# A change to a kernel

A Trainium2 kernel in raw Bass. Each change is traced through the code before it is run; then its result is given, and at the end why.

## The inputs

The reference program's inputs, by name, type and shape:

~~~text
x: float32 [2, 512, 128]
ctx_1024: float32 [2, 154, 128]
mask_BxS2_bk0: bool [2, 154]
mask_BxS_ik0: int32 [2, 512]
L0_xattn_Wq: float32 [32, 128]
L0_xattn_bq: float32 [32]
L0_xattn_Wk: float32 [32, 128]
L0_xattn_bk: float32 [32]
L0_xattn_Wo: float32 [128, 1024]
L0_xattn_bo: float32 [128]
L0_ffn_ln1_w: float32 [128]
L0_ffn_ln1_b: float32 [128]
L0_ffn_ln2_w: float32 [128]
L0_ffn_ln2_b: float32 [128]
L0_ffn_conv_w: float32 [128, 1, 3]
L0_ffn_attn_w: float32 [128, 384]
L0_ffn_proj_w: float32 [128, 128]
L0_ffn_router_w: float32 [128, 4]
L0_ffn_expert_wv: float32 [4, 128, 1024]
L0_ffn_expert_proj: float32 [4, 512, 128]
L1_xattn_Wq: float32 [128, 1024]
L1_xattn_Wkv: float32 [128, 2048]
L1_xattn_Wout: float32 [1024, 128]
L1_xattn_bout: float32 [128]
L1_ffn_Win: float32 [128, 64]
L1_ffn_bin_: float32 [64]
L1_ffn_W1: float32 [64, 16]
L1_ffn_b1: float32 [64, 16]
L1_ffn_W2: float32 [64, 16]
L1_ffn_b2: float32 [64]
L1_ffn_Wout: float32 [64, 128]
L1_ffn_bout: float32 [128]
~~~

## The kernel

This version passes the check below. Parts that the changes do not touch are left out, as marked.

~~~python
from contextlib import ExitStack
import numpy as np
import concourse.bass as bass
from concourse import mybir
F32 = mybir.dt.float32
BF16 = mybir.dt.bfloat16
I32 = mybir.dt.int32
U8 = mybir.dt.uint8
ALU = mybir.AluOpType
ACT = mybir.ActivationFunctionType
AX = mybir.AxisListType
P = 128
B, T, D = 2, 512, 128
QT = T // P
NT = B * QT
KEYS = 154
# ... lines 17 to 19 left out
HB, HDB = 16, 8
# ... lines 21 to 23 left out
UW = GH * KEYS
BLK = GH + GH // 4
E, FF = 4, 512
FC = FF // P
# ... lines 28 to 34 left out
M1 = 64
ROWS = 96
SPLIT = 9 * HDB
SHIFT = SPLIT + 3
HG = 4
# ... lines 40 to 42 left out
R_BO, R_BOUT1, R_BOUT2, R_RANK, R_N = 0, 1, 2, 3, 4
class Own:
    def __init__(self, eng, sem):
        self.eng, self.sem, self.n = eng, sem, 0
# ... lines 47 to 49 left out
    def wait(self):
        self.eng.wait_ge(self.sem, self.n)
class Carve:
    def __init__(self, tensor):
        self.t, self.at = tensor, 0
# ... lines 55 to 58 left out
    def bf16(self, cols, rows=P):
        return self.f32(cols // 2, rows).bitcast(BF16)
def program(nc, t_in, out):
    ctx = ExitStack()
    with ctx:
        def sb(name, shape, dt=F32):
            return ctx.enter_context(nc.sbuf_tensor(name, shape, dt))
        def sem(name):
            return ctx.enter_context(nc.semaphore(name))
        X = sb("X", [P, NT, D])
        U = sb("U", [P, NT, D])
        XN = sb("XN", [P, NT, D])
        XT = sb("XT", [P, B, T])
# ... lines 72 to 74 left out
        rowv = sb("rowv", [P, R_N, D])
# ... lines 76 to 89 left out
        umax = sb("umax", [P, 2, GH])
# ... lines 91 to 98 stand in the diff
        chosen = sb("chosen", [P, B, QT + 1, E], BF16)
# ... lines 100 to 116 left out
        rwc = sb("rwc", [P, E])
        lbias = sb("lbias", [P, E])
        ln2b = sb("ln2b", [P, P])
        b2r = sb("b2r", [M1, P])
        wout2 = sb("wout2", [P, D])
        WW = sb("WW", [P, GH, D])
        win2 = sb("win2", [P, P])
        cbias = sb("cbias", [P, D])
        aqkv = sb("aqkv", [P, 5, P])
        projw = sb("projw", [P, D])
# ... lines 127 to 139 left out
        vaug = c.f32(B * QT * HB * 32).rearrange("p (b t h m) -> p b t h m", b=B, t=QT, h=HB)
# ... lines 141 to 147 stand in the diff
        PN = [c.f32(BLK * P) for _ in range(2)]
        PT = [c.f32(BLK * P).rearrange("p (n q) -> p n q", n=BLK) for _ in range(2)]
# ... lines 150 to 154 left out
        at = c.at
# ... lines 156 to 165 left out
        ks, qs = [], []
# ... lines 167 to 177 stand in the diff
        c = Carve(big)
        wv = c.f32(E * 2 * FF).rearrange("p (e n) -> p e n", e=E)
        WS = c.f32(2 * 2 * FF).rearrange("p (r n) -> p r n", r=2)
        assert c.at <= HB * T - E * FC * D
        c.at = HB * T - E * FC * D
        pj = c.f32(E * FC * D).rearrange("p (e f d) -> p e f d", e=E, f=FC)
        c.at = HB * T
        sg = c.f32(2 * FF).rearrange("p (r f) -> p r f", r=2)
# ... lines 186 to 192 stand in the diff
        c = Carve(big)
        c.at = 3 * UW + 4 * BLK * P
# ... lines 195 to 198 left out
        PS = ctx.enter_context(nc.psum_tensor("PS", [P, 8, 512], F32))
# ... lines 200 to 203 left out
        F_QKV = (14,30)
# ... lines 205 to 211 stand in the diff
                    yield "k", c, 2
# ... lines 213 to 224 left out
        PREC = list(prec_jobs())
# ... lines 226 to 232 stand in the diff
        ld_x = [sem(f"ld_x{b}") for b in range(B)]
        ld_a, ld_wq, ld_wo, ld_mask, ld_vec, ld_cst, ld_rows, ld_c, ld_b, ld_moe, ld_d = (sem(n) for n in (
# ... lines 235 to 238 left out
        LNS = ("a", "u", "b", "m", "c", "d")
# ... lines 240 to 243 left out
        ln_T = {n: sem(f"ln_T_{n}") for n in LNS if n != "u"}
# ... lines 245 to 247 left out
        preC_mm, preC_act = sem("preC_mm"), sem("preC_act")
# ... lines 249 to 258 left out
        qkv_mm, qkv_read, v_ready, qk_ready, part_step = (sem(n) for n in (
            "qkv_mm", "qkv_read", "v_ready", "qk_ready", "part_step"))
        part_ready = [sem(f"part_ready{b}") for b in range(B)]
        scr_written = [sem(f"scr_written{b}") for b in range(B)]
        stack_ready = [[sem(f"stack_ready{b}_{g}") for g in range(HB // HG)] for b in range(B)]
# ... lines 264 to 272 stand in the diff
        logit_mm, routed = sem("logit_mm"), sem("routed")
        chosen_ready, rank_mm, placed = sem("chosen_ready"), sem("rank_mm"), sem("placed")
        slots_zeroed = sem("slots_zeroed")
        scattered = [sem(f"scattered{b}") for b in range(B)]
        slots_loaded = [[sem(f"slots_loaded{b}_{part}") for part in range(2)] for b in range(B)]
# ... lines 278 to 282 left out
        w_ready, rw2_ready, rw2_mm, rwc_ready = sem("w_ready"), sem("rw2_ready"), sem("rw2_mm"), sem("rwc_ready")
        cb_mm, cb_ready, b2_ready, inner_ready, ww_ready = (sem(n) for n in (
# ... lines 285 to 291 left out
        LN_BANK = 7
        R_AT, R_COLS = 64, (QT + 1) * E
        Q4_BANK = (2, 7)
        LN_B_BANK = (3, LN_BANK)
# ... lines 296 to 307 left out
        J_EARLY1 = 6
# ... lines 309 to 341 stand in the diff
        @block.sync
        def _(sp):
# ... lines 344 to 367 left out
            for b in range(B):
                sp.dma_start(scr_x[b].rearrange("(s p) d -> p s d", p=P),
                             zrow[:].unsqueeze(1).to_broadcast([P, SLOTS, D])).then_inc(slots_zeroed, 16)
            for j in range(2):
                sp.dma_start(win2[:, 64 * j:64 * j + 64], i["D_Win"]).then_inc(ld_d, 16)
                sp.dma_start(wout2[64 * j:64 * j + 64, :], i["D_Wout"]).then_inc(ld_d, 16)
            sp.wait_ge(tile_mm["A"], NT)
            sp.wait_ge(onesb_ready, 1)
# ... lines 376 to 381 stand in the diff
                    sp.dma_start(scr_qk[b, 1].rearrange("(x y d) h t -> y (d h) x t", x=3, y=3)[a],
# ... lines 383 to 402 stand in the diff
                    sp.wait_ge(slot_turned, len(SLOT_PARTS) * b)
                for part, (lo, hi) in enumerate(SLOT_PARTS):
# ... lines 405 to 408 left out
            for k, ((lo, hi), _) in enumerate(PIECES):
                sp.wait_ge(ffn_added, k + 1)
                sp.dma_start(out.rearrange("b (t p) d -> p (b t) d", p=P)[:, lo:hi, :], X[:, lo:hi, :]).then_inc(stored, 16)
            sp.wait_ge(stored, 16 * len(PIECES))
        @block.gpsimd
        def _(pool):
# ... lines 415 to 457 left out
# ... lines 458 to 463 stand in the diff
            pool.wait_ge(scr_written[0], 16 * 6)
            pool.tensor_copy(P3[:, :, 0, :], qk).then_inc(part_ready[1], 1)
            pool.wait_ge(part_ready[1], 1)
# ... lines 467 to 475 stand in the diff
# ... lines 476 to 478 left out
            def gather(b, tiles=range(QT)):
                pool.wait_ge(slots_stored[b], 16)
                for t in tiles:
                    pool.indirect_dma_start(XN[:, QT * b + t, :], None, scr_y[b],
# ... lines 483 to 492 stand in the diff
                for n in range(QT * b, QT * b + QT):
                    pool.tensor_scalar(XN[:, n, :], U[:, n, :], mv[:, n, 0:1], rstd[:, n:n + 1],
                                       ALU.subtract, ALU.mult).then_inc(ln_norm["m"], 1)
# ... lines 496 to 501 stand in the diff
# ... lines 502 to 517 left out
        def _(dve):
# ... lines 519 to 690 left out
# ... lines 691 to 746 stand in the diff
                own(dve.tensor_tensor(X[:, s, :], X[:, s, :], U[:, s, :], ALU.add))
                own.wait()
            def weigh_router():
# ... lines 750 to 752 left out
                dve.tensor_scalar(rw2[:], rw[:], vec[:, V_LN2W:V_LN2W + 1], None, ALU.mult).then_inc(rw2_ready, 1)
                dve.tensor_scalar(ln2b[:], ones[:], vec[:, V_LN2B:V_LN2B + 1], None, ALU.mult).then_inc(rw2_ready, 1)
            def centre_router():
                dve.wait_ge(rw2_mm, 1)
                dve.wait_ge(rw2_ready, 2)
                dve.scalar_tensor_tensor(rwc[:], PS[:, LN_BANK, 0:E], -1.0 / D, rw2[:], ALU.mult, ALU.add).then_inc(rwc_ready, 1)
                dve.tensor_copy(lbias[:], PS[:, LN_BANK, E:2 * E]).then_inc(rwc_ready, 1)
# ... lines 760 to 766 stand in the diff
                own(dve.tensor_tensor(lg[:, 0, s], lg[:, 3, s], lbias[:].unsqueeze(1).to_broadcast([P, QT, E]), ALU.add))
                own.wait()
                own(dve.tensor_reduce(mx[:, 0, s], lg[:, 0, s], AX.X, ALU.max))
                own.wait()
                own(dve.tensor_tensor(lg[:, 1, s], lg[:, 0, s], mx[:, 0, s].unsqueeze(2).to_broadcast([P, QT, E]), ALU.is_equal))
                own.wait()
                own(dve.tensor_tensor(lg[:, 2, s], lg[:, 1, s],
                                      rowv[:, R_RANK, 0:QT * E].rearrange("p (n e) -> p n e", e=E), ALU.mult))
                own.wait()
                own(dve.tensor_reduce(mx[:, 1, s], lg[:, 2, s], AX.X, ALU.max))
                own.wait()
                dve.wait_ge(zeroed, Z_ALL)
                dve.tensor_tensor(chosen[:, b, 0:QT], lg[:, 2, s], mx[:, 1, s].unsqueeze(2).to_broadcast([P, QT, E]),
# ... lines 780 to 786 stand in the diff
                                             ALU.is_lt, ALU.mult))
                own.wait()
                own(dve.tensor_reduce(place[:], sums[:], AX.X, ALU.add))
                own.wait()
                own(dve.scalar_tensor_tensor(rank[:, 0], place[:, 0:E].unsqueeze(1).to_broadcast([P, QT, E]), float(P), R[:, 0:QT, :],
                                             ALU.mult, ALU.add))
                own(dve.tensor_tensor(past[:], place[:, E:2 * E - 1].unsqueeze(1).to_broadcast([P, SLOTS, E - 1]),
                                      slotk[:], ALU.is_le))
                own.wait()
                own(dve.tensor_tensor(rank[:, 1], rank[:, 0], chosen[:, b, 0:QT], ALU.mult))
                own(dve.tensor_tensor(past[:], past[:], slotw[:], ALU.mult))
                own.wait()
                own(dve.tensor_reduce(posf[:], rank[:, 1], AX.X, ALU.add))
                own(dve.tensor_reduce(slot_ef[:], past[:].rearrange("p s e -> p (s e)"), AX.X, ALU.add))
# ... lines 801 to 813 stand in the diff
            def gates(n):
# ... lines 815 to 818 left out
                dve.tensor_tensor(G[:, n % 2], sg[:, n % 2], PS[:, 2 * (n % 2) + 1, :], ALU.mult).then_inc(g_ready, 1)
# ... lines 820 to 823 left out
            def add_experts(b):
# ... lines 825 to 857 stand in the diff
# ... lines 858 to 935 left out
        def _(act):
            def copy(dst, src, scale=1.0):
                return act.activation(dst, src, ACT.Copy, scale=scale)
# ... lines 939 to 1014 left out
            units("A", {0: first_copies, 1: lambda: copy_A(4, len(PREA)),
                        NT: lambda: copy_C(0, F_UNIT[0]),
                        NT + 1: lambda: copy_C(F_UNIT[0], F_UNIT[1])})
            ln1 = (vec[:, V_LN1W:V_LN1W + 1], vec[:, V_LN1B:V_LN1B + 1])
# ... lines 1019 to 1036 stand in the diff
            ln2 = (vec[:, V_LN2W:V_LN2W + 1], vec[:, V_LN2B:V_LN2B + 1])
# ... lines 1038 to 1055 left out
            for n in range(B * 4 * QT * 2):
                s, pair = divmod(n, 2)
                w = T - P * (s % QT)
# ... lines 1059 to 1070 stand in the diff
                    act.wait_ge(ld_moe, 32)
                if pair and S_COPY <= s < S_COPY + 4:
# ... lines 1073 to 1124 left out
        def _(pe):
            def mm(o, lhsT, rhs, start=True, stop=True):
                return pe.matmul(o, lhsT, rhs, start=start, stop=stop)
            def hold_clock(bank, n):
                for _ in range(n):
                    mm(PS[:, bank, :].rearrange("p (a n) -> p a n", a=4), onesb[:],
                       onesb[:].unsqueeze(1).to_broadcast([P, 4, P]))
# ... lines 1132 to 1249 left out
            def fold_C(n0, n1):
# ... lines 1251 to 1253 left out
                for n in range(n0, n1):
                    kind, i, _ = PREC[n]
                    bank = fold_bank(n)
# ... lines 1257 to 1259 left out
                    if n == F_LATE:
                        pe.wait_ge(ln_T["b"], B)
# ... lines 1262 to 1269 stand in the diff
                        pe.wait_ge(preC_act, done[1 + PREC.index(("k", i // 2, 2))])
                    elif kind in ("vw", "vr"):
                        pe.wait_ge(preC_act, done[1 + PREC.index(("v", 2 * i[0] + 1, 1))])
# ... lines 1273 to 1320 left out
            def queries_keys(b):
# ... lines 1322 to 1326 left out
                for s in range(4):
                    mm(PS[:, 3 + s, :], aqkv[:, s, :], HC2[:, b, :]).then_inc(qkv_mm, 1)
# ... lines 1329 to 1334 left out
            fold_C(F_QKV[1], F_LATE)
# ... lines 1336 to 1382 stand in the diff
                if s < 16:
                    pe.wait_ge(st_masked, 2 * s + 2)
# ... lines 1385 to 1421 stand in the diff
                for qt in range(QT):
                    i = pe.transpose(PS[:, LN_BANK, qt * P:qt * P + P], yn[:, qt], ident)
                i.then_inc(yT_mm, 1)
# ... lines 1425 to 1431 stand in the diff
                mm(PS[:, LN_BANK, 0:E], ones[:], rw2[:])
# ... lines 1433 to 1438 stand in the diff
            def logits(b):
                pe.wait_ge(ln_T["m"], b + 1)
# ... lines 1441 to 1451 stand in the diff
                           start=False, stop=t == QT - 1)
                i.then_inc(rank_mm, 1)
            def turn_slots(b, part):
                lo, hi = SLOT_PARTS[part]
                pe.wait_ge(slots_loaded[b][part], 16)
# ... lines 1457 to 1462 stand in the diff
            slot_of = []
            def load_slots(b):
                pe.wait_ge(placed, b + 1)
                packed = pe.value_load(slot_e[0:1, b, 0:1], min_val=0, max_val=E ** SLOTS - 1)
                for t in range(SLOTS):
# ... lines 1468 to 1485 stand in the diff
                        i = mm(o, ks[b][:, h, kt * P:kt * P + P], qs[b][:, h, kt * P:T], stop=b == 0)
# ... lines 1487 to 1501 stand in the diff
                elif s == S_LN:
# ... lines 1503 to 1520 stand in the diff
# ... lines 1521 to 1676 left out
    t_in = {k[3:]: nc.dram_tensor(k, a.shape, mybir.dt.from_np(a.dtype), kind="ExternalInput").ap()
            for k, a in arrays.items()}
# ... lines 1679 to 1682 left out
~~~

## The check

Each version is built for the chip and then run in the instruction-level simulator with its race detector on. The run must end, and the outputs must be finite and agree with the reference within bounds. A version can fail by a data race, a semaphore race, a deadlock, NaN or inf, wrong values, a read of memory that it has not written, or a refusal by the build. The simulator fills memory that was never written with NaN and refuses most reads of bytes that still belong to an earlier tile.

## Change 1, to the kernel above

~~~diff
--- before.py
+++ after.py
@@ -91,8 +91,9 @@
         usum = sb("usum", [P, 3, GH])
         urec = sb("urec", [P, 3, GH])
         mB = sb("mB", [P, B, HB, QT])
-        nmf = sb("nmf", [HB * QT, 3, P])
-        nm3 = sb("nm3", [HB * QT, B, 3, P], BF16)
+        mp = sb("mp", [P, 2, 3, HG * QT], BF16)
+        mr = sb("mr", [P, HG * QT])
+        nm3 = sb("nm3", [3 * HG * QT, 2, P], BF16)
         rB = sb("rB", [P, 2, HB])
         lg = sb("lg", [P, 4, NT, E])
         mx = sb("mx", [P, 2, NT])
@@ -141,7 +142,7 @@
         yg = c.f32(4 * T).rearrange("p (g q) -> p g q", g=4)
         yn = c.f32(QT * D).rearrange("p (t d) -> p t d", t=QT)
         yT = c.f32(T).rearrange("p (t q) -> p t q", t=QT)
-        BIGW = 22000
+        BIGW = 22016
         big = sb("big", [P, BIGW])
         c = Carve(big)
         Pt = [c.f32(UW).rearrange("p (h k) -> p h k", h=GH) for _ in range(3)]
@@ -167,11 +168,11 @@
         for b in range(B):
             ks.append(c.bf16(HB * T, SHIFT).rearrange("p (h t) -> p h t", h=HB))
             qs.append(c.bf16(HB * T, SHIFT).rearrange("p (h t) -> p h t", h=HB))
+        P3 = c.bf16(2 * 3 * T).rearrange("p (s a t) -> p s a t", s=2, a=3)
         at = c.at
         qk = c.f32(2 * T).rearrange("p (s t) -> p s t", s=2)
         tsin = c.f32(2 * T).rearrange("p (s t) -> p s t", s=2)
-        P3 = c.bf16(2 * 3 * T).rearrange("p (s a t) -> p s a t", s=2, a=3)
-        assert c.at <= BIGW, c.at
+        assert c.at <= at + 4 * T
         c.at = at
         PTb = c.f32(8 * T).rearrange("p (n q) -> p n q", n=8)
         assert c.at <= BIGW, c.at
@@ -186,7 +187,7 @@
         G = c.f32(2 * FF).rearrange("p (r f) -> p r f", r=2)
         YS = c.f32(B * SLOTS * D).rearrange("p (b s d) -> p b s d", b=B, s=SLOTS)
         assert c.at <= 2 * HB * T
-        c.at = 2 * HB * T + 8 * T
+        c.at = 2 * HB * T
         XS = c.f32(SLOTS * D).rearrange("p (s d) -> p s d", s=SLOTS)
         assert c.at <= BIGW, c.at
         XST = [HC2[:].rearrange("p b t -> p (b t)"), HT[:].rearrange("p b t -> p (b t)")]
@@ -205,7 +206,6 @@
         F_LN = 26
         F_LATE = 32
         F_VALUES = 42
-        F_BETWEEN = 46
         def prec_jobs():
             for c in range(HC // 2 + 1):
                 if c < HC // 2:
@@ -226,7 +226,7 @@
         def fold_bank(n):
             if n < F_LATE:
                 return n % 3
-            return 6 + n % 2 if n < F_BETWEEN else 7 - n % 2
+            return 7 if n % 2 else 4
         for b in range(B):
             PREC.insert(F_QKV[b], ("xv", b, 1))
         N_PREC = sum(j[2] for j in PREC)
@@ -264,9 +264,8 @@
         ones_ready = sem("ones_ready")
         s_mm, s_max = sem("s_mm"), sem("s_max")
         s1_mm, s1_max = sem("s1_mm"), sem("s1_max")
-        m_turned = sem("m_turned")
-        m_part = [sem(f"m_part{b}") for b in range(B)]
-        m_ready = [sem(f"m_ready{b}") for b in range(B)]
+        m_part, m_turned, m_copied = sem("m_part"), sem("m_turned"), sem("m_copied")
+        m_ready = [sem(f"m_ready{r}") for r in range(2)]
         st_mm, st_exp, st_masked, av_step, yg_ready = sem("st_mm"), sem("st_exp"), sem("st_masked"), sem("av_step"), sem("yg_ready")
         y_turned, y_norm, yT_mm, yT_ready, proj_mm, attn_added = (sem(n) for n in (
             "y_turned", "y_norm", "yT_mm", "yT_ready", "proj_mm", "attn_added"))
@@ -309,33 +308,44 @@
         J_EARLY = 4
         J_LATE = 7
         J_DIRECT = 3
-        Y_BANK = (4, 5, 6, 4)
-        M_TURN = 32 + 1
-        M_MERGE = 32 + 6
-        S_MAX = (64 - M_MERGE) // 2
-        S_TAIL = 17
-        S_LN = 19
-        S_CB = 22
+        AV_BANK = 4
+        GROUP_BANK = ((7, 7, 7, 7), (6, 5, 6, 5))
+        LOGIT_BANK = (7, 6)
+        PROJ_BANK = (7, 5)
+        CB_AT, M_AT = P, 3 * P
+        M0 = 20
+        M_STEPS = 22
+        M_CHUNK = 2 * HG
+        N_CHUNK = B * HB // HG
+        M_CHUNK0 = 14
+        S_CHUNK = (None, 0, 3, 7, 11, 15, 20, 23)
+        S_SPLIT = {2: 2, 6: 3, 10: 4, 14: 5}
+        S_VAUG = 2
+        S_TAIL = 18
+        S_LN = 21
+        S_CB = 25
         S_RANK = 24
-        S_GROUP = (23, 26, 30)
         S_COPY = 27
         SLOT_PARTS = ((0, QT), (QT, SLOTS))
         N_ROUTE, N_LNC, N_UNIT = 1, SLOTS + 3, NS - 1
         U_LNC, U_LND = 2 * QT - 1, 2 * QT + 6
         PREA = [(kind, b, k) for b in range(B) for kind, k in (("vw", 0), ("vw", 1), ("vr", 0))]
-        def max_parts(m):
-            if m < M_MERGE:
-                return [((0, 1), 2 * (m % 3), s_mm, s_max, m + 1)]
-            k = 2 * (m - M_MERGE)
-            return [((j,), 5 + (k + j) % 3, s1_mm, s1_max, k + j + 1) for j in range(2)]
+        def first_bank(m):
+            return (0, 2, 5)[(m - M0) % 3]
+        RING = []
+        for m in range(M0, 64):
+            RING += [(m, (0, 1))] if m % QT < QT // 2 else [(m, (0,)), (m, (1,))]
+        assert len(RING) == 3 * M_STEPS
+        def ring_bank(k):
+            return 5 + k % 2
+        def ring_done(c):
+            return sum(m < M_CHUNK * (c + 1) for m, _ in RING)
         def y_bank(n):
             return 4 if n >= NS - 2 else 5 - n % 2
         def score_bank(st, u):
             return 5 if st == "C" and u == 0 else 0
         def slot_bank(b, part):
             return 6 if part else LN_BANK
-        def av_bank(b, g):
-            return 4 + g % 2 if b else 4
         ident = cst[:, 0, :]
         identb, mask_qk, mask_kq = cstb[:, 0, :], cstb[:, 1, :], cstb[:, 2, :]
         block = ctx.enter_context(nc.Block())
@@ -376,6 +386,12 @@
             for b in range(B):
                 sp.dma_start(ks[b][SPLIT:SHIFT].rearrange("r h t -> r (h t)").rearrange("r (n p) -> r n p", p=P),
                              onesb[0:3].unsqueeze(1).to_broadcast([3, HB * T // P, P])).then_inc(ones_ready, 16)
+            def store_maxima(c):
+                b, g = divmod(c, HB // HG)
+                sp.wait_ge(m_copied, c + 1)
+                for a in range(3):
+                    sp.dma_start(qs[b][SPLIT + a:SPLIT + a + 1, HG * g:HG * g + HG].rearrange("r h (t q) -> r (h t) q", q=P),
+                                 nm3[HG * QT * a:HG * QT * (a + 1), c % 2]).then_inc(m_ready[c % 2], 16)
             for b in range(B):
                 for a in range(3):
                     sp.wait_ge(part_ready[b], a + 1)
@@ -383,20 +399,17 @@
                                  P3[:, 1, a, :].unsqueeze(1).to_broadcast([P, 3, T])).then_inc(scr_written[b], 16)
                     sp.dma_start(scr_qk[b, 0].rearrange("(x y d) h t -> x (d h) y t", x=3, y=3)[a],
                                  P3[:, 0, a, :].unsqueeze(1).to_broadcast([P, 3, T])).then_inc(scr_written[b], 16)
+                if b:
+                    store_maxima(0)
                 sp.wait_ge(scr_written[b], 16 * 6)
                 for g in range(HB // HG):
                     hs = slice(HG * g, HG * g + HG)
                     sp.dma_start(ks[b][0:SPLIT, hs, :], scr_qk[b, 1, :, hs, :]).then_inc(stack_ready[b][g], 16)
                     sp.dma_start(qs[b][0:SPLIT, hs, :], scr_qk[b, 0, :, hs, :]).then_inc(stack_ready[b][g], 16)
-            for b in range(B):
-                sp.wait_ge(*((s1_mm, 2 * (64 - M_MERGE)) if b else (s_mm, 32)))
-                for a in range(3):
-                    sp.wait_ge(m_part[b], a + 1)
-                    sp.dma_start(qs[b][SPLIT + a:SPLIT + a + 1].rearrange("r h (t q) -> r (h t) q", q=P),
-                                 nm3[:, b, a]).then_inc(m_ready[b], 16)
-            sp.wait_ge(st_mm, 32)
-            sp.dma_start(wv, i["wv"].rearrange("e p n -> p e n")).then_inc(ld_moe, 16)
-            sp.dma_start(pj, i["pj"].rearrange("e (f p) d -> p e f d", p=P)).then_inc(ld_moe, 16)
+                    if b and g == 0:
+                        store_maxima(1)
+            for c in range(2, N_CHUNK):
+                store_maxima(c)
             for b in range(B):
                 sp.wait_ge(scattered[b], 16 * QT)
                 if b:
@@ -458,6 +471,22 @@
             ln_rsqrt("u", (1,))
             pool.wait_ge(tile_mm["A"], NT)
             ln_rsqrt("b", (1,))
+            def split_maxima(c):
+                b, g = divmod(c, HB // HG)
+                m = mB[:, b, HG * g:HG * g + HG, :].rearrange("p h t -> p (h t)")
+                pool.wait_ge(s_max, min(M_CHUNK * (c + 1), M0))
+                if c >= 2:
+                    pool.wait_ge(s1_max, ring_done(c))
+                    pool.wait_ge(m_turned, c - 1)
+                if c:
+                    pool.wait_ge(m_part, 3 * c)
+                pool.tensor_copy(mp[:, c % 2, 0], m).then_inc(m_part, 1)
+                pool.wait_ge(m_part, 3 * c + 1)
+                pool.tensor_tensor(mr[:], m, mp[:, c % 2, 0], ALU.subtract).then_inc(part_step, 1)
+                pool.wait_ge(part_step, c + 2)
+                pool.tensor_copy(mp[:, c % 2, 1], mr[:]).then_inc(m_part, 1)
+                pool.wait_ge(m_part, 3 * c + 2)
+                pool.tensor_tensor(mp[:, c % 2, 2], mr[:], mp[:, c % 2, 1], ALU.subtract).then_inc(m_part, 1)
             pool.wait_ge(qkv_read, 4 * B)
             pool.tensor_tensor(qk, qk, tsin, ALU.add).then_inc(qk_ready, 1)
             pool.wait_ge(qk_ready, B)
@@ -467,9 +496,11 @@
             pool.tensor_tensor(qk, qk, P3[:, :, 0, :], ALU.subtract).then_inc(part_step, 1)
             pool.wait_ge(part_step, 1)
             pool.tensor_copy(P3[:, :, 1, :], qk).then_inc(part_ready[1], 1)
+            split_maxima(0)
             pool.wait_ge(part_ready[1], 2)
             pool.tensor_tensor(P3[:, :, 2, :], qk, P3[:, :, 1, :], ALU.subtract).then_inc(part_ready[1], 1)
             pool.wait_ge(part_ready[1], 3)
+            split_maxima(1)
             def scatter(b):
                 pool.wait_ge(placed, b + 1)
                 pool.wait_ge(slots_zeroed, 16 * B)
@@ -483,10 +514,13 @@
                                             bass.IndirectOffsetOnAxis(ap=pos[:, b, t:t + 1], axis=0)).then_inc(gathered[b], 16)
             for n in range(2 * 16):
                 s, pair = divmod(n, 2)
-                slot = 4 * (s % 2) + 2 * pair
+                slot = 4 * ((s + 1) % 2) + 2 * pair
                 pool.wait_ge(st_exp, n + 1)
                 pool.affine_select(PTb[:, slot:slot + 2, 0:P], PTb[:, slot:slot + 2, 0:P], [[0, 2], [1, P]], ALU.is_ge, 0.0,
                                    base=0, channel_multiplier=-1).then_inc(st_masked, 1)
+                if pair and s in S_SPLIT:
+                    split_maxima(S_SPLIT[s])
+            split_maxima(6)
             def apply_m(b):
                 pool.wait_ge(ln_rstd["m"], b + 1)
                 pool.wait_ge(v_ready, 3 * B)
@@ -496,6 +530,8 @@
             for b in range(B):
                 ln_rsqrt("m", (b,))
                 apply_m(b)
+                if b == 0:
+                    split_maxima(7)
                 pool.wait_ge(ln_norm["m"], QT * b + QT)
                 scatter(b)
             gather(0)
@@ -691,56 +727,41 @@
             ln_apply("b", U, XN, 1)
             convolve(1)
             rotate(1)
-            def split_maxima(b):
-                dve.wait_ge(m_turned, b + 1)
-                mt = PS[0:HB * QT, 6, 0:P]
-                own(dve.tensor_scalar(nmf[:, 0], mt, -1.0, None, ALU.mult))
-                own.wait()
-                dve.tensor_copy(nm3[:, b, 0], nmf[:, 0]).then_inc(m_part[b], 1)
-                dve.wait_ge(m_part[b], 1)
-                own(dve.tensor_tensor(nmf[:, 1], nmf[:, 0], nm3[:, b, 0], ALU.subtract))
-                own.wait()
-                dve.tensor_copy(nm3[:, b, 1], nmf[:, 1]).then_inc(m_part[b], 1)
-                dve.wait_ge(m_part[b], 2)
-                dve.tensor_tensor(nm3[:, b, 2], nmf[:, 1], nm3[:, b, 1], ALU.subtract).then_inc(m_part[b], 1)
             def maximum(m):
+                hp, qt = divmod(m, QT)
+                bank = first_bank(m)
+                dve.wait_ge(s_mm, m + 1)
+                dve.tensor_reduce(mB[:, 0, 2 * hp:2 * hp + 2, qt], PS[:, bank:bank + 2, 0:(qt + 1) * P],
+                                  AX.X, ALU.max, negate=True).then_inc(s_max, 1)
+            def ring_maximum(k):
+                m, heads = RING[k]
                 b, n = divmod(m, 32)
                 hp, qt = divmod(n, QT)
-                for heads, bank, mm_done, max_done, count in max_parts(m):
-                    k = len(heads)
-                    h = 2 * hp + heads[0]
-                    dve.wait_ge(mm_done, count)
-                    dve.tensor_reduce(mB[:, b, h:h + k, qt], PS[:, bank:bank + k, 0:(qt + 1) * P],
-                                      AX.X, ALU.max).then_inc(max_done, 1)
-            def copy_outputs(b, groups):
-                for g in groups:
-                    dve.wait_ge(av_step, QT * (4 * b + g + 1))
-                    if b:
-                        dve.wait_ge(y_turned, QT * b)
-                    dve.tensor_copy(yg[:, g, :], PS[:, av_bank(b, g), :]).then_inc(yg_ready, 1)
-            def normalise_first():
-                for qt in range(QT):
-                    n = qt
-                    dve.wait_ge(y_turned, n + 1)
-                    yv = PS[:, Y_BANK[qt], :].rearrange("p (h m) -> p h m", h=HB)
-                    own(dve.reciprocal(rB[:, n % 2, :].unsqueeze(2), yv[:, :, HDB:HDB + 1]))
-                    own.wait()
-                    dve.tensor_tensor(yn[:, qt].rearrange("p (h d) -> p h d", h=HB), yv[:, :, 0:HDB],
-                                      rB[:, n % 2, :].unsqueeze(2).to_broadcast([P, HB, HDB]), ALU.mult).then_inc(y_norm, 1)
-            def normalise_group(g):
-                n = QT + g
+                h, w = 2 * hp + heads[0], (qt + 1) * P
+                dve.wait_ge(s1_mm, k + 1)
+                dve.tensor_reduce(mB[:, b, h:h + len(heads), qt],
+                                  PS[:, ring_bank(k), 0:len(heads) * w].rearrange("p (j w) -> p j w", w=w),
+                                  AX.X, ALU.max, negate=True).then_inc(s1_max, 1)
+            def copy_outputs(b, g):
+                dve.wait_ge(av_step, QT * (4 * b + g + 1))
+                if b:
+                    dve.wait_ge(y_turned, g + 1)
+                dve.tensor_copy(yg[:, g, :], PS[:, AV_BANK, :]).then_inc(yg_ready, 1)
+            def normalise_group(b, g):
+                n = QT * b + g
                 dve.wait_ge(y_turned, n + 1)
-                yv = PS[:, av_bank(1, g), :].rearrange("p (t j m) -> p t j m", t=QT, j=4)
+                yv = PS[:, GROUP_BANK[b][g], :].rearrange("p (t j m) -> p t j m", t=QT, j=4)
                 r = rB[:, n % 2, :].rearrange("p (t j) -> p t j", t=QT)
                 own(dve.reciprocal(r.unsqueeze(3), yv[:, :, :, HDB:HDB + 1]))
                 own.wait()
-                dve.wait_ge(yT_mm, 1)
+                if b:
+                    dve.wait_ge(yT_mm, 1)
                 dve.tensor_tensor(yn[:].rearrange("p t (h d) -> p t h d", h=HB)[:, :, 4 * g:4 * g + 4, :], yv[:, :, :, 0:HDB],
                                   r.unsqueeze(3).to_broadcast([P, QT, 4, HDB]), ALU.mult).then_inc(y_norm, 1)
             def add_attention(b):
                 dve.wait_ge(proj_mm, b + 1)
                 s = slice(QT * b, QT * b + QT)
-                dve.tensor_tensor(U[:, s, :], PS[:, 5, :].rearrange("p (t d) -> p t d", t=QT), U[:, s, :],
+                dve.tensor_tensor(U[:, s, :], PS[:, PROJ_BANK[b], :].rearrange("p (t d) -> p t d", t=QT), U[:, s, :],
                                   ALU.add).then_inc(attn_added, 1)
             def x_plus_u(b):
                 s = slice(QT * b, QT * b + QT)
@@ -760,7 +781,7 @@
             def route(b):
                 s = slice(QT * b, QT * b + QT)
                 dve.wait_ge(logit_mm, b + 1)
-                L = PS[:, 6, b * QT * E:(b + 1) * QT * E].rearrange("p (n e) -> p n e", e=E)
+                L = PS[:, LOGIT_BANK[b], b * QT * E:(b + 1) * QT * E].rearrange("p (n e) -> p n e", e=E)
                 dve.wait_ge(ln_rstd["m"], b + 1)
                 dve.tensor_tensor(lg[:, 3, s], L, rstd[:, s].unsqueeze(2).to_broadcast([P, QT, E]), ALU.mult).then_inc(routed, 1)
                 dve.wait_ge(routed, b + 1)
@@ -780,7 +801,7 @@
                                   ALU.is_equal).then_inc(chosen_ready, 1)
             def place_rows(b):
                 dve.wait_ge(rank_mm, b + 1)
-                R = PS[:, 6, R_AT + b * R_COLS:R_AT + (b + 1) * R_COLS].rearrange("p (t e) -> p t e", e=E)
+                R = PS[:, LOGIT_BANK[b], R_AT + b * R_COLS:R_AT + (b + 1) * R_COLS].rearrange("p (t e) -> p t e", e=E)
                 own(dve.tensor_tensor(over[:], R[:, QT, :].unsqueeze(2).to_broadcast([P, E, QT]), fullk[:], ALU.is_gt))
                 own.wait()
                 own(dve.scalar_tensor_tensor(sums[:], lower[:], 0.0, over[:].rearrange("p e k -> p (e k)").unsqueeze(1).to_broadcast([P, 2 * E, E * QT]),
@@ -801,13 +822,14 @@
                 own.wait()
                 own(dve.tensor_copy(slot_e[:, b], slot_ef[:]))
                 dve.tensor_copy(pos[:, b], posf[:]).then_inc(placed, 1)
-            def fold_last():
+            def weigh_last():
                 dve.wait_ge(ld_d, 64)
                 for j in range(GH):
                     dve.tensor_scalar(WW[:, j, :], wout2[:], vec[:, V_W2 + j:V_W2 + j + 1], None, ALU.mult).then_inc(ww_ready, 1)
                 dve.tensor_scalar(b2r[:], ones[0:M1, :], vec[0:M1, V_B2:V_B2 + 1], None, ALU.mult).then_inc(b2_ready, 1)
+            def bias_last():
                 dve.wait_ge(cb_mm, 1)
-                dve.tensor_tensor(cbias[:], PS[:, LN_BANK, 0:D], rowv[:, R_BOUT2, :], ALU.add).then_inc(cb_ready, 1)
+                dve.tensor_tensor(cbias[:], PS[:, LN_BANK, CB_AT:CB_AT + D], rowv[:, R_BOUT2, :], ALU.add).then_inc(cb_ready, 1)
             def ln_m(b):
                 ln_stats("m", U, b, lambda: dve.wait_ge(attn_added, b + 1))
                 x_plus_u(b)
@@ -825,33 +847,37 @@
                 dve.wait_ge(gathered[b], 16 * QT)
                 s = slice(QT * b, QT * b + QT)
                 dve.tensor_tensor(X[:, s, :], X[:, s, :], XN[:, s, :], ALU.add).then_inc(moe_added, 1)
-            for m in range(M_TURN):
+            for m in range(M0):
                 maximum(m)
-            split_maxima(0)
-            for m in range(M_TURN, M_MERGE):
-                maximum(m)
-            for step in range(S_MAX + 1):
-                if step < S_MAX:
-                    maximum(M_MERGE + 2 * step)
-                    maximum(M_MERGE + 2 * step + 1)
-                if step >= QT and step % QT == 0:
-                    copy_outputs(0, (step // QT - 1,))
-                if step == QT:
+            for s in range(2 * 16):
+                g = (s - 5) // QT
+                if s % QT == 1 and s >= 5:
+                    copy_outputs(*divmod(g, 4))
+                if s < M_STEPS:
+                    ring_maximum(3 * s)
+                if s % QT == 2 and s >= 6 and not 4 <= g < 5:
+                    normalise_group(*divmod(g, 4))
+                if s == 1:
                     weigh_router()
-            split_maxima(1)
-            centre_router()
-            copy_outputs(0, range(S_MAX // QT, 4))
-            normalise_first()
-            add_attention(0)
-            ln_m(0)
-            copy_outputs(1, (0,))
-            fold_last()
-            route(0)
-            normalise_group(0)
-            place_rows(0)
-            for g in range(1, 4):
-                copy_outputs(1, (g,))
-                normalise_group(g)
+                elif s == 4:
+                    centre_router()
+                elif s == S_TAIL + 2:
+                    add_attention(0)
+                    ln_m(0)
+                elif s == S_TAIL + 5:
+                    route(0)
+                    normalise_group(1, 0)
+                elif s == S_CB - 1:
+                    weigh_last()
+                elif s == S_RANK + 1:
+                    place_rows(0)
+                elif s == S_CB + 1:
+                    bias_last()
+                if s < M_STEPS:
+                    ring_maximum(3 * s + 1)
+                    ring_maximum(3 * s + 2)
+            copy_outputs(1, 3)
+            normalise_group(1, 3)
             add_attention(1)
             ln_stats("m", U, 1, lambda: dve.wait_ge(attn_added, 2))
             row_bias = lambda u: rowbias[:, tile(u // 2)]
@@ -1019,18 +1045,26 @@
             ln_out("b", HT[:, :, 2:T + 2], *ln1, seqs=(0,))
             copy_C(F_UNIT[1], F_LN)
             ln_out("b", HT[:, :, 2:T + 2], *ln1, seqs=(1,))
-            copy_C(F_LN, F_VALUES)
-            act.wait_ge(preC_act, sum(j[2] for j in PREC[:F_VALUES]))
-            for b in range(B):
+            def values(b):
                 v = vaug[:, b].rearrange("p t h m -> p (t h) m")
                 copy(v[:, :, 0:HDB], XN[:, QT * b:QT * b + QT, :].rearrange("p t (h d) -> p (t h) d", h=HB)).then_inc(v_ready, 1)
                 copy(v[:, :, HDB:HDB + 1], ones[:, 0:QT * HB].unsqueeze(2)).then_inc(v_ready, 1)
-                copy_C(F_VALUES + 2 * b, F_VALUES + 2 * b + 1)
+            def no_values(b):
+                v = vaug[:, b].rearrange("p t h m -> p (t h) m")
                 copy(v[:, :, HDB + 1:32], ones[:, 0:32 - HDB - 1].unsqueeze(1).to_broadcast([P, QT * HB, 32 - HDB - 1]),
                      0.0).then_inc(v_ready, 1)
-                copy_C(F_VALUES + 2 * b + 1, F_VALUES + 2 * b + 2)
-            copy_C(F_VALUES + 2 * B, len(PREC))
-            act.wait_ge(scr_written[B - 1], 16 * 6)
+            def copy_maxima(c):
+                act.wait_ge(m_turned, c + 1)
+                if c >= 2:
+                    act.wait_ge(m_ready[c % 2], 16 * 3 * (c // 2))
+                copy(nm3[:, c % 2], PS[0:3 * HG * QT, LN_BANK, M_AT:M_AT + P]).then_inc(m_copied, 1)
+            copy_C(F_LN, F_VALUES)
+            act.wait_ge(preC_act, sum(j[2] for j in PREC[:F_VALUES]))
+            values(0)
+            copy_C(F_VALUES, F_VALUES + 1)
+            copy_maxima(0)
+            no_values(0)
+            copy_C(F_VALUES + 1, len(PREC))
             def turn_outputs(b):
                 act.wait_ge(yT_mm, b + 1)
                 copy(yT[:].rearrange("p t q -> p (t q)"), PS[:, LN_BANK, :]).then_inc(yT_ready, 1)
@@ -1059,12 +1093,24 @@
                 act.wait_ge(st_mm, n + 1)
                 if s >= 2:
                     act.wait_ge(av_step, s - 1)
-                slot = 4 * (s % 2) + 2 * pair
+                elif n == 2:
+                    act.wait_ge(part_ready[1], 3)
+                slot = 4 * ((s + 1) % 2) + 2 * pair
                 act.activation(PTb[:, slot:slot + 2, 0:w], PS[:, 2 * pair:2 * pair + 2, 0:w], ACT.Exp,
                                scale=float(HDB) ** -0.5).then_inc(st_exp, 1)
-                if n == 2 * S_TAIL + 1:
+                if not pair and s - 1 in S_CHUNK:
+                    copy_maxima(S_CHUNK.index(s - 1))
+                if n == 2 * S_VAUG:
+                    act.wait_ge(preC_act, N_PREC)
+                    values(1)
+                elif n == 2 * S_VAUG + 2:
+                    no_values(1)
+                elif n == 2 * 16 - 1:
+                    act.dma_start(wv, t_in["wv"].rearrange("e p n -> p e n")).then_inc(ld_moe, 16)
+                    act.dma_start(pj, t_in["pj"].rearrange("e (f p) d -> p e f d", p=P)).then_inc(ld_moe, 16)
+                elif n == 2 * S_TAIL + 2:
                     turn_outputs(0)
-                if n == 2 * S_LN + 1:
+                elif n == 2 * S_LN + 2:
                     ln_out("m", XT, seqs=(0,))
                 if n == 2 * S_COPY:
                     load_experts(0)
@@ -1262,8 +1308,6 @@
                         pe.wait_ge(qkv_read, 4 * B)
                     elif 3 <= n < F_LATE:
                         pe.wait_ge(preC_act, done[n - 2])
-                    elif n == F_BETWEEN + 1:
-                        pe.wait_ge(m_part[0], 1)
                     elif n >= F_LATE + 2:
                         pe.wait_ge(preC_act, done[n - 1])
                     if kind == "kk":
@@ -1336,47 +1380,52 @@
             pe.wait_ge(preC_act, sum(j[2] for j in PREC[:F_LATE]))
             pe.wait_ge(qkv_read, 4 * B)
             pe.wait_ge(consts_ready, 2)
-            def turn_maxima(b):
-                pe.wait_ge(*((s1_max, 2 * (64 - M_MERGE)) if b else (s_max, 32)))
-                if b:
-                    pe.wait_ge(m_part[0], 1)
-                pe.transpose(PS[0:HB * QT, 6, 0:P], mB[:, b].rearrange("p h t -> p (h t)"), ident).then_inc(m_turned, 1)
+            def turn_maxima(c):
+                pe.wait_ge(m_part, 3 * (c + 1))
+                if c:
+                    pe.wait_ge(m_copied, c)
+                if 3 <= c <= 5:
+                    pe.wait_ge(y_norm, c - 2)
+                elif c == 6:
+                    pe.wait_ge(attn_added, 1)
+                elif c == 7:
+                    pe.wait_ge(ln_T["m"], 1)
+                mm(PS[0:3 * HG * QT, LN_BANK, M_AT:M_AT + P], mp[:, c % 2].rearrange("p a n -> p (a n)"), identb).then_inc(m_turned, 1)
+            def scores_of(b, h, qt, o):
+                w = (qt + 1) * P
+                mm(o, qs[b][0:SPLIT, h, qt * P:w], ks[b][0:SPLIT, h, 0:w], stop=False)
+                return mm(o[:, w - P:w], identb, mask_qk, start=False)
             def scores_for_maximum(m):
+                hp, qt = divmod(m, QT)
+                if m % M_CHUNK == 0:
+                    pe.wait_ge(stack_ready[0][m // M_CHUNK], 32)
+                if m >= 3:
+                    pe.wait_ge(s_max, m - 2)
+                for j in range(2):
+                    i = scores_of(0, 2 * hp + j, qt, PS[:, first_bank(m) + j, 0:(qt + 1) * P])
+                i.then_inc(s_mm, 1)
+            def ring_scores(k):
+                m, heads = RING[k]
                 b, n = divmod(m, 32)
                 hp, qt = divmod(n, QT)
                 w = (qt + 1) * P
-                if n % (QT * HG // 2) == 0:
-                    pe.wait_ge(stack_ready[b][2 * hp // HG], 32)
-                if m == M_MERGE:
-                    pe.wait_ge(m_part[0], 1)
-                    pe.wait_ge(preC_act, N_PREC)
-                elif 3 <= m < M_MERGE:
-                    pe.wait_ge(s_max, m - 2)
-                for heads, bank, mm_done, _, count in max_parts(m):
-                    if m > M_MERGE and count > 3:
-                        pe.wait_ge(s1_max, count - 3)
-                    for j in heads:
-                        h = 2 * hp + j
-                        o = PS[:, bank + j - heads[0], 0:w]
-                        mm(o, qs[b][0:SPLIT, h, qt * P:w], ks[b][0:SPLIT, h, 0:w], stop=False)
-                        i = mm(o[:, w - P:w], identb, mask_qk, start=False)
-                    i.then_inc(mm_done, 1)
+                if n % M_CHUNK == 0:
+                    pe.wait_ge(stack_ready[b][n // M_CHUNK], 32)
+                if k < 2:
+                    pe.wait_ge(s_max, M0)
+                else:
+                    pe.wait_ge(s1_max, k - 1)
+                for at, j in enumerate(heads):
+                    i = scores_of(b, 2 * hp + j, qt, PS[:, ring_bank(k), at * w:at * w + w])
+                i.then_inc(s1_mm, 1)
             late = F_LATE
-            for m in range(32):
+            for m in range(M0):
                 scores_for_maximum(m)
-                if m >= 3 and m % 2 == 1 and late < F_BETWEEN:
+                if m >= 2 and late < len(PREC):
                     fold_C(late, late + 1)
                     late += 1
-            for m in range(32, M_TURN):
-                scores_for_maximum(m)
-            pe.wait_ge(preC_act, sum(j[2] for j in PREC[:F_BETWEEN]))
-            hold_clock(7, 5)
-            turn_maxima(0)
-            for m in range(M_TURN, M_MERGE):
-                scores_for_maximum(m)
-                if late < len(PREC):
-                    fold_C(late, late + 1)
-                    late += 1
+                if m == M_CHUNK0:
+                    turn_maxima(0)
             def outputs(s):
                 bg, kt = divmod(s, QT)
                 b, g = divmod(bg, 4)
@@ -1385,37 +1434,34 @@
                 else:
                     pe.wait_ge(st_exp, 2 * s + 2)
                 if s == 0:
+                    pe.wait_ge(v_ready, 3)
+                    pe.wait_ge(preC_act, N_PREC)
+                elif s == 16:
                     pe.wait_ge(v_ready, 3 * B)
-                if kt == 0:
-                    if b == 0 and g >= 1:
-                        pe.wait_ge(yg_ready, bg)
-                    elif bg == 4:
-                        pe.wait_ge(y_norm, QT)
-                    elif bg == 5:
-                        pe.wait_ge(attn_added, 1)
-                    elif bg >= 6:
-                        pe.wait_ge(y_norm, bg - 1)
+                if kt == 0 and bg:
+                    pe.wait_ge(yg_ready, bg)
                 for j in range(4):
-                    i = mm(PS[32 * j:32 * j + 32, av_bank(b, g), kt * P:T], vaug[:, b, kt, 4 * g + j, :],
-                           PTb[:, 4 * (s % 2) + j, 0:T - kt * P], start=kt == 0, stop=kt == QT - 1)
+                    i = mm(PS[32 * j:32 * j + 32, AV_BANK, kt * P:T], vaug[:, b, kt, 4 * g + j, :],
+                           PTb[:, 4 * ((s + 1) % 2) + j, 0:T - kt * P], start=kt == 0, stop=kt == QT - 1)
                 i.then_inc(av_step, 1)
-            def turn_outputs():
-                pe.wait_ge(yg_ready, 4)
-                pe.wait_ge(m_part[B - 1], 1)
+            def turn_group(b, g):
+                pe.wait_ge(yg_ready, 4 * b + g + 1)
+                if b:
+                    if g < 2:
+                        pe.wait_ge(s1_max, len(RING))
+                    else:
+                        pe.wait_ge(y_norm, 4 + g - 1)
+                else:
+                    pe.wait_ge(m_copied, g + 3)
+                    if g:
+                        pe.wait_ge(y_norm, g)
+                    else:
+                        pe.wait_ge(rwc_ready, 2)
                 for qt in range(QT):
-                    if qt == QT - 1:
-                        pe.wait_ge(y_norm, 1)
-                    for g in range(4):
-                        i = pe.transpose(PS[:, Y_BANK[qt], g * P:g * P + P], yg[:, g, qt * P:qt * P + P], ident)
-                    i.then_inc(y_turned, 1)
-            def turn_group(g):
-                pe.wait_ge(yg_ready, 4 + g + 1)
-                for qt in range(QT):
-                    i = pe.transpose(PS[:, av_bank(1, g), qt * P:qt * P + P], yg[:, g, qt * P:qt * P + P], ident)
+                    i = pe.transpose(PS[:, GROUP_BANK[b][g], qt * P:qt * P + P], yg[:, g, qt * P:qt * P + P], ident)
                 i.then_inc(y_turned, 1)
             def turn_normalised(b):
                 pe.wait_ge(y_norm, QT * b + QT)
-                pe.wait_ge(rwc_ready, 2)
                 if b:
                     pe.wait_ge(cb_ready, 1)
                     pe.wait_ge(slot_T, len(SLOT_PARTS))
@@ -1425,7 +1471,7 @@
             def project_outputs(b):
                 pe.wait_ge(yT_ready, b + 1)
                 for qt in range(QT):
-                    i = mm(PS[:, 5, qt * P:qt * P + P], yT[:, qt], projw[:])
+                    i = mm(PS[:, PROJ_BANK[b], qt * P:qt * P + P], yT[:, qt], projw[:])
                 i.then_inc(proj_mm, 1)
             def sum_router():
                 pe.wait_ge(rw2_ready, 2)
@@ -1433,6 +1479,8 @@
                 mm(PS[:, LN_BANK, E:2 * E], ln2b[:], rw[:]).then_inc(rw2_mm, 1)
             def turn_sums(b):
                 pe.wait_ge(attn_added, b + 1)
+                if b == 0:
+                    pe.wait_ge(m_copied, 7)
                 for t in range(QT):
                     i = pe.transpose(PS[:, LN_BANK, t * P:t * P + P], U[:, QT * b + t, :], ident)
                 i.then_inc(ln_turned["m"], 1)
@@ -1441,11 +1489,11 @@
                 pe.wait_ge(rwc_ready, 2)
                 for t in range(QT):
                     n = QT * b + t
-                    i = mm(PS[:, 6, n * E:n * E + E], XT[:, b, t * P:t * P + P], rwc[:])
+                    i = mm(PS[:, LOGIT_BANK[b], n * E:n * E + E], XT[:, b, t * P:t * P + P], rwc[:])
                 i.then_inc(logit_mm, 1)
             def rank_rows(b):
                 pe.wait_ge(chosen_ready, b + 1)
-                R = PS[:, 6, R_AT + b * R_COLS:R_AT + (b + 1) * R_COLS].rearrange("p (t e) -> p t e", e=E)
+                R = PS[:, LOGIT_BANK[b], R_AT + b * R_COLS:R_AT + (b + 1) * R_COLS].rearrange("p (t e) -> p t e", e=E)
                 mm(R, beforeb[:], chosen[:, b], stop=False)
                 for t in range(QT):
                     i = mm(R[:, t + 1:, :], onesb[:], chosen[:, b, t:t + 1, :].to_broadcast([P, QT - t, E]),
@@ -1457,6 +1505,8 @@
                 if part == 0:
                     pe.wait_ge(cb_ready, 1)
                     pe.wait_ge(ln_T["m"], b + 1)
+                elif b == 0:
+                    pe.wait_ge(y_norm, QT + 3)
                 for t in range(lo, hi):
                     i = pe.transpose(PS[:, slot_bank(b, part), (t - lo) * P:(t - lo) * P + P], XS[:, t, :], ident)
                 i.then_inc(slot_turned, 1)
@@ -1468,18 +1518,17 @@
                     slot_of.append(pe.snap((packed >> (2 * t)) & (E - 1)))
             for s in range(2 * 16):
                 b, step = divmod(s, 16)
-                if s == 16:
-                    outputs(s - 1)
-                if step == 0:
+                if s == 0:
                     pe.wait_ge(ones_ready, 16 * B)
-                    pe.wait_ge(m_ready[b], 16 * 3)
                 g, kt = divmod(step, QT)
                 w = T - kt * P
+                if kt == 0:
+                    pe.wait_ge(m_ready[s // QT % 2], 16 * 3 * (s // QT // 2 + 1))
                 for pair in range(2):
                     if s >= 1:
                         pe.wait_ge(st_exp, 2 * (s - 1) + pair + 1)
                     else:
-                        pe.wait_ge(s_max, M_MERGE - 1 + pair)
+                        pe.wait_ge(s_max, M0 - 2 + pair)
                     for j in range(2):
                         h = 4 * g + 2 * pair + j
                         o = PS[:, 2 * pair + j, 0:w]
@@ -1487,15 +1536,15 @@
                         if b:
                             i = mm(o[:, 0:P], identb, mask_kq, start=False)
                     i.then_inc(st_mm, 1)
-                    if s < S_MAX:
-                        scores_for_maximum(M_MERGE + 2 * s + pair)
-                if s >= 1 and s != 16:
+                    if s < M_STEPS:
+                        ring_scores(3 * s + pair)
+                if s >= 1:
                     outputs(s - 1)
-                if s == S_MAX:
-                    turn_maxima(1)
+                if s < M_STEPS:
+                    ring_scores(3 * s + 2)
+                if s == 2:
                     sum_router()
-                if s == 16:
-                    turn_outputs()
+                elif s == S_TAIL:
                     turn_normalised(0)
                 elif s == S_TAIL + 1:
                     project_outputs(0)
@@ -1503,18 +1552,22 @@
                     turn_sums(0)
                 elif s == S_LN + 1:
                     logits(0)
+                elif s == S_RANK:
+                    rank_rows(0)
                 elif s == S_CB:
                     pe.wait_ge(b2_ready, 1)
-                    mm(PS[:, LN_BANK, 0:D], b2r[:], wout2[0:M1, :]).then_inc(cb_mm, 1)
-                elif s == S_RANK:
-                    rank_rows(0)
-                if s in S_GROUP:
-                    turn_group(S_GROUP.index(s))
+                    mm(PS[:, LN_BANK, CB_AT:CB_AT + D], b2r[:], wout2[0:M1, :]).then_inc(cb_mm, 1)
+                if s in S_CHUNK:
+                    turn_maxima(S_CHUNK.index(s))
+                if s >= 5 and s % QT == 1 and s != 21:
+                    turn_group(*divmod((s - 5) // QT, 4))
+                elif s == M_STEPS:
+                    turn_group(1, 0)
             outputs(31)
             turn_slots(0, 0)
             turn_slots(0, 1)
             load_slots(0)
-            turn_group(3)
+            turn_group(1, 3)
             pj_flat = pj.rearrange("p e f d -> p (e f d)")
             def hidden(n, half, bank):
                 b, i = divmod(n, SLOTS)
~~~

### Trace

1. The hunks, in order.
- `nmf`, `nm3` give way to `mp` [128,2,3,16] bf16, `mr`, `nm3` [48,2,128].
- `BIGW` 22016; `P3` carved before `at`; `XS` moves to 2·HB·T.
- `fold_bank` for late jobs: 7 if odd, else 4.
- Semaphores: `m_part`, `m_turned`, `m_copied`, `m_ready[0..1]`.
- New bank tables, `RING`, chunk schedule.
- SP: `store_maxima`; the `wv`/`pj` loads leave SP.
- Pool: `split_maxima(0..7)`; `PTb` slot parity flipped.
- DVE: negated maxima, ring maxima, new 32-step loop; logits, rank, projection and bias of b=0 in bank 7.
- ACT: `values`, `copy_maxima`, `wv`/`pj` DMAs; `scr_written` wait removed.
- PE: `turn_maxima` into bank 7 columns 384:512, ring scores in banks 5/6, outputs in bank 4, `turn_group(b, g)`.

2. Space in `big`, in fp32 words. The start of the carve is left out; the old `2*HB*T + 8*T` implies `ks`/`qs` fill 0..16384. `P3` 1536 ends at 17920 = `at`. `qk`, `tsin` end at 19968 = at + 4T, so the assert holds. `PTb` ends at 17920 + 4096 = 22016 = `BIGW`. Growth is 64 bytes here, while `nm3` shrinks and `nmf` goes.

3. Overlays. `PTb` slots 0..3 cover `qk`/`tsin`. s=0 uses slot 4; s=1 uses slot 0 behind `act.wait_ge(part_ready[1], 3)` at n=2, the last Pool read of `qk`. `P3` no longer lies under `PTb`, so the removed `scr_written` wait has nothing left to guard. `XS` covers `P3`, but SP loads it after `sp.wait_ge(scr_written[b], 96)`. `wv`/`pj` cover `ks[0]`/`qs[0]` and are issued after `act.wait_ge(st_mm, 32)`, which follows every b=0 matmul. The tensors of lines 195 to 198 are left out.

4. Counts. m = 20..63 is 11 groups of 2 + 4 entries: 66 = 3·22. `ring_done` for c = 2..7 is 6, 18, 30, 42, 54, 66. `first_bank` gives 0, 2, 5 for m = 17, 18, 19. s=0 pair 0 (banks 0, 1) waits `s_max` 18, pair 1 (banks 2, 3) waits 19, ring k<2 waits 20. Ring k waits `s1_max` k−1, the reader of k−2 in the same bank. Two heads in one bank need w ≤ 256, true for qt 0 and 1; head 0's group ends before head 1's start clears the bits.

5. Indexing of `done`. With three banks, job n waits `done[n - 2]` and must free job n−3, so `done[k]` covers jobs 0..k−1. Late job n therefore waits for jobs up to n−2. Folds run at m = 2..19, jobs 32..49. `len(PREC)` is left out; the old branch `n == F_BETWEEN + 1` points to at least 48 jobs.

6. Can the chunks deadlock? c=0: Pool needs `s_max` 8. At m=14 PE folds job 44, which needs `done[43]`, given by `copy_C(42, 43)` before `copy_maxima(0)`; then it turns. c=1: turned at the end of s=0, copied at ACT s=1, needed at s=4. c=2..5: split after s = 2, 6, 10, 14, turned at 3, 7, 11, 15 with `y_norm` 1, 2, 3 from DVE steps 6, 10, 14. c=6: turned at s=20 behind `attn_added`; DVE reaches `add_attention(0)` after `ring_maximum(60)`, and ring 62 needs only `s1_max` 61. c=7: turned at 23, needed at 28. The printed waits form no cycle.

7. Chunk buffers and semaphores. `mp[:, c % 2]` is rewritten behind `m_turned` c−1; `nm3[:, c % 2]` behind `m_ready[c % 2]` 48·(c//2); `mr` behind `m_part` 3c. `part_step` is 1 before chunk 0, so `c + 2` matches. Each `m_ready` has only one chunk's three DMAs in flight when 48·k is awaited. The matmul is bf16 [128,48] against `identb` into fp32 PSUM, and Pool touches only SBUF. The handling of `negate=True` is not printed.

8. Bank 7 at `turn_maxima(0)`. Job 43 is in bank 7, still uncopied. ACT reads it only after `act.wait_ge(m_turned, 1)`, so the accesses are ordered. Whether its columns reach 384 is left out.

9. Bank 7 at `turn_maxima(1)`. Is the PE write ordered after ACT's `copy_C(F_VALUES + 1, len(PREC))`? PE waits between the last fold and this matmul: `ones_ready`, `m_ready[0]` 48, `s_max`, `s1_max` 1, `m_part` 6, `m_copied` 1. `m_copied` 1 and `m_ready[0]` come from `copy_maxima(0)`, which precedes those copies. `m_part` 6 traces to `s_max` 16. At s=0 there is no `st_exp` wait, and `pe.wait_ge(preC_act, N_PREC)` now sits in `outputs(0)`, first called at s=1. The old `pe.wait_ge(preC_act, N_PREC)` at `M_MERGE` is gone. If the last job is odd (49 or 47), its copy out of bank 7 is covered by nothing; if even, it waits only for jobs up to n−2, leaving the odd one before it open unless a kind wait covers it. So a PE write to partitions 0..47 of bank 7 and an ACT read of bank 7 stand unordered. The Trainium skill, "PSUM — Partial Sum Buffer", states that two engines on one bank and quadrant collide even at disjoint columns.

10. Bank 7 at step 4. `centre_router` reads columns 0:8 on DVE after `ring_maximum(12)`, which follows `turn_maxima(2)` on PE. ACT's `copy_maxima(2)` reads the same bank after exp n=8. No semaphore links the two readers, and the same skill page counts read against read as a collision.

11. Bank 7 late, with both accesses in printed lines. `turn_maxima(7)` at PE s=23 waits `m_part` 24, `m_copied` 7, `ln_T["m"]` 1; none follows DVE `route(0)`, which reads columns 0:16 at its step 23. `rank_rows(0)` at s=24 waits only `chosen_ready`, while ACT's `copy_maxima(7)` reads the bank after n=48. The `cb_mm` matmul at s=25 waits `b2_ready` from DVE step 24, then writes columns 128:256 while `place_rows(0)` reads 64:84 at DVE step 25. Before the change logits and rank sat in bank 6 and the bias in bank 7; now they share one. These pairs have disjoint bytes but no order.

12. Remaining banks. Bank 4: `outputs(0)` waits for all folds, later groups wait `yg_ready` bg. `turn_group(0, g)` waits `m_copied` g+3 and, for g ≥ 1, `y_norm` g; for g = 0 it waits `rwc_ready` 2 instead. `turn_group(1, 0..1)` waits `s1_max` 66; g=2, 3 wait `y_norm` 5, 6; `turn_slots(0, 1)` waits `y_norm` 7 for bank 6. `v_ready` 3 is `values(0)` plus `no_values(0)`, and 6 arrives by ACT n=6. Each of these has its closing line.

13. Weighing. Space, counts and liveness hold on the printed lines. The missing orders all lie in bank 7, and they are absent on every schedule. First met is step 9, the turn of chunk 1 against the last fold copies; then step 10; then the three pairs of step 11, which do not depend on unseen lines. A pass would need disjoint columns of a bank to go unreported. The forecast is a data race in PSUM bank 7.

Verdict before the run: it fails with a data race (chance of passing: 30 in 100).

### Result

The version failed with a data race.

~~~text
PsumBankConflict: PSUM bank conflict (core 0): PE WRITE(PS) and the earlier Activation READ(PS) both use PSUM bank 7, partitions 0-31, and nothing orders them: the earlier instruction is Activation instruction #151 and engine PE is only synchronized with Activation instructions through #149.
Prior Instruction I-1901 : ACT Activation wait:S[preC_mm]>=50 out=[dt.float32@vwCr_set+896:[[1024, 128], [1, 128]]] in=[dt.float32@PS_set+3584:[[4096, 128], [1, 128]], 0, 1, 0] func=ActivationFunctionType.Copy  update:S[preC_act]++1
Current Instruction I-3340 :  PE Matmult wait:S[m_copied]>=1 out=[dt.float32@PS_set+3968:[[4096, 48], [1, 128]]] in=[dt.bfloat16@cstb_set:[[384, 128], [1, 128]], dt.bfloat16@mp_set+48:[[96, 128], [1, 48]]] start_tensor_calc=True stop_tensor_calc=True tile_size=(128, 64) tile_position=(0, 0)  update:S[m_turned]++1
~~~

## Trying a fix

Step 9 found it: I-3340 is `turn_maxima(1)`, waiting only `m_copied` 1; I-1901, Activation #151, copies the fifty-count last fold, odd job 49, in bank 7. PE stops at #149, job 47. It needs `N_PREC`; the pairs of steps 10 and 11 need closing waits too.

~~~diff
--- before.py
+++ after.py
@@ -776,4 +776,5 @@
             def centre_router():
                 dve.wait_ge(rw2_mm, 1)
+                dve.wait_ge(m_copied, 3)
                 dve.wait_ge(rw2_ready, 2)
                 dve.scalar_tensor_tensor(rwc[:], PS[:, LN_BANK, 0:E], -1.0 / D, rw2[:], ALU.mult, ALU.add).then_inc(rwc_ready, 1)
@@ -1385,10 +1386,12 @@
                 if c:
                     pe.wait_ge(m_copied, c)
-                if 3 <= c <= 5:
+                if c == 1:
+                    pe.wait_ge(preC_act, N_PREC)
+                elif 3 <= c <= 5:
                     pe.wait_ge(y_norm, c - 2)
                 elif c == 6:
                     pe.wait_ge(attn_added, 1)
                 elif c == 7:
-                    pe.wait_ge(ln_T["m"], 1)
+                    pe.wait_ge(routed, 1)
                 mm(PS[0:3 * HG * QT, LN_BANK, M_AT:M_AT + P], mp[:, c % 2].rearrange("p a n -> p (a n)"), identb).then_inc(m_turned, 1)
             def scores_of(b, h, qt, o):
@@ -1494,4 +1497,5 @@
             def rank_rows(b):
                 pe.wait_ge(chosen_ready, b + 1)
+                pe.wait_ge(m_copied, N_CHUNK)
                 R = PS[:, LOGIT_BANK[b], R_AT + b * R_COLS:R_AT + (b + 1) * R_COLS].rearrange("p (t e) -> p t e", e=E)
                 mm(R, beforeb[:], chosen[:, b], stop=False)
@@ -1557,4 +1561,5 @@
                 elif s == S_CB:
                     pe.wait_ge(b2_ready, 1)
+                    pe.wait_ge(placed, 1)
                     mm(PS[:, LN_BANK, CB_AT:CB_AT + D], b2r[:], wout2[0:M1, :]).then_inc(cb_mm, 1)
                 if s in S_CHUNK:
~~~

`N_PREC` covers job 49; `m_copied` 3, `routed` 1, `m_copied` 8 and `placed` 1 order the other bank 7 pairs. New waits risk a deadlock, but each increment comes from work that needs nothing behind its waiter: the last chunk is copied after exp 48, whose scores precede `rank_rows(0)`, and `place_rows(0)` needs only step 24's rank. A fault in left-out lines, or a wrong sum, may still have been hidden. Chance of passing: 77 in 100.

The patched version passed the check.

The run bears out the first wait; not run on a chip. The four other waits were not tested alone. The patch cures the fault, giving up the overlap of `turn_maxima(1)` with the last fold copies, and of PE's work from the `cb_mm` matmul on with the end of `place_rows(0)`, whose last lines no longer read bank 7. "job 49" and "job 47" are likely: they rest on left-out job counts. "waiting only `m_copied` 1" is false: `turn_maxima(1)` also waits `m_part` 6, which traces to `s_max` 16 and orders none of the last fold copies. "`place_rows(0)` needs only step 24's rank" speaks of its own wait, `rank_mm` 1: `copy_outputs(1, 1)` stands before it on DVE and needs `av_step` 24 and `y_turned` 2, which PE gives before `rank_rows(0)`.

## Why change 1 failed

The rule comes from the Trainium skill, "PSUM — Partial Sum Buffer": two engines in one bank and 32-partition quadrant collide even at disjoint columns. Before the change the turn wrote bank 6, and `m == M_MERGE` waited `N_PREC`. A chip would be harmed when the two accesses overlap: that page reports status 1004 and wrong data for the reader; not run.

The trace in hindsight. Step 9 decided it and named the reported pair; its doubt over `len(PREC)`, resting on left-out lines, is likely settled at 50 jobs. In step 3, "every b=0 matmul" is false as written: `outputs(15)` is issued after `st_mm` 32. It reads `vaug` and `PTb` only; the b=0 score matmuls, which read `ks[0]` and `qs[0]`, are all covered.

Step 10 holds: `copy_maxima(2)` follows exp n=8, whose scores PE issues after `ring_scores(11)` waited `s1_max` 10 only, so the two readers stay unlinked. PE's `sum_router` at s=2 leaves no earlier gap, since PE has by then waited `st_exp` 4, from exp n=3, which ACT issues after `copy_maxima(1)`.

Steps 2, 3, 5 and 8 leaned on left-out lines. The pairs of steps 10 and 11 were never reported by a run, since the first run stopped at step 9's pair. The patched version orders all four, so its pass does not show which of them the check would have refused.

To carry over. When a change moves an access into a PSUM bank that other engines also use, list every engine's accesses to that bank. Find a chain of semaphores and program order between each two accesses by different engines that share a 32-partition quadrant, disjoint columns and two reads included. Check too whether a moved wait such as `preC_act` `N_PREC` still comes before the new write in PE program order.
